# A change to a kernel

A Trainium2 kernel in raw Bass. Each change is traced through the code before it is run; then its result is given, and at the end why.

## The inputs

From the reference program:

~~~python
kernel_name = 'mk_seq_preln_d1_jaxref_r8_c82277'
_drawn_inputs = setup_inputs
def setup_inputs(seed: int=0):
    np.random.seed(seed)
    _w = jnp.asarray
    def _L0_attn_setup():
        import jax, jax.numpy as jnp
        import numpy as np
        D_ATT_IN = 128
        NUM_HEADS = 16
        D_Q = 64
        D_V = 64
        D_MODEL = 128
        def _trunc_normal(key, shape, std):
            return jax.random.truncated_normal(key, -3.0, 3.0, shape, dtype=jnp.float32) * std
        key = jax.random.key(seed)
        k_x, k_q, k_k, k_v, k_o = jax.random.split(key, 5)
        def init_w(k, out_f, in_f):
            s = np.sqrt(2.0 / (in_f + out_f))
            return _trunc_normal(k, (out_f, in_f), s)
        return {'in_features': jax.random.normal(k_x, (4, 256, D_ATT_IN), dtype=jnp.float32), 'w_q': init_w(k_q, NUM_HEADS * D_Q, D_ATT_IN), 'w_k': init_w(k_k, NUM_HEADS * D_Q, D_ATT_IN), 'w_v': init_w(k_v, NUM_HEADS * D_V, D_ATT_IN), 'w_o': init_w(k_o, D_MODEL, NUM_HEADS * D_V)}
    _L0_attn_in = _L0_attn_setup()
    def _L0_ffn_setup():
        import jax, jax.numpy as jnp
        import numpy as np
        E, K, D, H = (8, 2, 128, 256)
        B, S = (1, 128)
        def _grouped_swiglu(x_sorted, counts, w1, w2, w3):
            if hasattr(jax.lax, 'ragged_dot'):
                gs = counts.astype(jnp.int32)
                h = jax.nn.silu(jax.lax.ragged_dot(x_sorted, w1, gs)) * jax.lax.ragged_dot(x_sorted, w3, gs)
                return jax.lax.ragged_dot(h, w2, gs)
            pos = jnp.arange(x_sorted.shape[0])
            eid = jnp.searchsorted(jnp.cumsum(counts), pos, side='right')
            out = jnp.zeros((x_sorted.shape[0], w2.shape[-1]), x_sorted.dtype)
            for e in range(w1.shape[0]):
                xm = jnp.where((eid == e)[:, None], x_sorted, 0.0)
                he = jax.nn.silu(xm @ w1[e]) * (xm @ w3[e])
                out = out + he @ w2[e]
            return out
        key = jax.random.key(seed)
        k0, k1, k2, k3, k4 = jax.random.split(key, 5)
        sD = 1.0 / np.sqrt(D)
        sH = 1.0 / np.sqrt(H)
        return {'hidden_states': jax.random.normal(k0, (B, S, D), jnp.float32), 'gate_w': jax.random.normal(k1, (E, D), jnp.float32) * sD, 'w1': jax.random.normal(k2, (E, D, H), jnp.float32) * sD, 'w2': jax.random.normal(k3, (E, H, D), jnp.float32) * sH, 'w3': jax.random.normal(k4, (E, D, H), jnp.float32) * sD}
    _L0_ffn_in = _L0_ffn_setup()
    _d = {'L0_attn_in_features': _L0_attn_in['in_features'], 'L0_attn_w_q': _L0_attn_in['w_q'], 'L0_attn_w_k': _L0_attn_in['w_k'], 'L0_attn_w_v': _L0_attn_in['w_v'], 'L0_attn_w_o': _L0_attn_in['w_o'], 'L0_ffn_gate_w': _L0_ffn_in['gate_w'], 'L0_ffn_w1': _L0_ffn_in['w1'], 'L0_ffn_w2': _L0_ffn_in['w2'], 'L0_ffn_w3': _L0_ffn_in['w3']}
    _x0 = _d['L0_attn_in_features']
    _d['L0_attn_in_features'] = jax.random.normal(jax.random.fold_in(jax.random.key(seed), 1), (4, 1024, 128), dtype=_x0.dtype)
    del _x0
    return _d
def setup_inputs(seed=0):
    import zlib
    import numpy as np
    out = dict(_drawn_inputs(seed))
    spreads = {}
    factors = {}
    for name, (base, spread) in spreads.items():
        noise = np.random.default_rng([zlib.crc32(name.encode()), seed]).standard_normal(out[name].shape)
        drawn = base * np.exp(spread * noise) if base else spread * noise
        out[name] = jnp.asarray(drawn.astype(out[name].dtype))
    for name, factor in factors.items():
        out[name] = (out[name] * factor).astype(out[name].dtype)
    return out
~~~

## The kernel

This version passes the check below. Parts that the changes do not touch are left out, as marked.

~~~python
from contextlib import ExitStack
import numpy as np
import concourse.bass as bass
from concourse import mybir
P = 128
B, S, D = 4, 1024, 128
E, H, K = 8, 256, 2
F_ATT = 1024
EPS = 1e-5
N_TOK = B * S
QT = S // P
PAIR = 2
# ... lines 13 to 19 stand in the diff
ROW = D + 4
COL_DEST, COL_W = D, D + 1
STRETCH = N_TOK + P
LANES = 8
# ... lines 24 to 29 stand in the diff
IN_RANGE = "counts add up to K * N_TOK, and the expert number of a list entry is clamped to E - 1"
WIDE = 2 * H + H // P * D
LIST0 = 4
XT_LEAD, TV_LEAD, S_LEAD = 3, 2, 1
STAT1_LEAD, NORM1_LEAD, STAT1_GROUP = 9, 4, 4
PV_LAG, X1_LAG, NORM2_LAG, X2T_LAG, L_LAG, TOP_LAG = 1, 2, 3, 4, 5, 6
ROUTE_LAG, RANK_LAG, PLACE_LAG = 6, 7, 8
def build(nc, x, w_q, w_k, w_v, w_o, gate_w, w1, w2, w3, out):
    f32, bf16 = mybir.dt.float32, mybir.dt.bfloat16
    i32, u32 = mybir.dt.int32, mybir.dt.uint32
    ALU, ACT, AX = mybir.AluOpType, mybir.ActivationFunctionType, mybir.AxisListType
    ds = bass.ds
    xs = nc.dram_tensor("expert_rows", (XS_ROWS, ROW), f32, kind="Internal").ap()
    yb = nc.dram_tensor("choice_rows", (YB_ROWS, D), f32, kind="Internal").ap()
    ctx = ExitStack()
    with ctx:
        def sb(name, shape, dt=f32):
            return ctx.enter_context(nc.sbuf_tensor(name, shape, dt))
        def pb(name):
            return ctx.enter_context(nc.psum_tensor(name, [P, 512], f32))
        def sem(name):
            return ctx.enter_context(nc.semaphore(name))
        X = sb("X", [P, N_TILES, D])
# ... lines 53 to 61 left out
        before = sb("before", [P, P], bf16)
        onesb = sb("onesb", [P, P], bf16)
        halves = sb("halves", [P, STAT1_GROUP])
        iota8 = sb("iota8", [P, E])
        stretch0 = sb("stretch0", [P, E])
# ... lines 67 to 77 left out
        rows = sb("rows", [P, ROWS_RING, K, ROW])
        top, topi = sb("top", [P, N_TILES, 8]), sb("topi", [P, N_TILES, 8], u32)
        dlog, elog = sb("dlog", [P, N_TILES, 8]), sb("elog", [P, N_TILES, 8])
        esum, einv = sb("esum", [P, N_TILES]), sb("einv", [P, N_TILES])
        hot = sb("hot", [P, N_TILES, K, E], bf16)
# ... lines 83 to 95 stand in the diff
        xt = sb("xt", [P, LANES, ROW])
        xTs = sb("xTs", [P, 2, P])
        sil, g = sb("sil", [P, 2, H]), sb("g", [P, 2, H])
        gTs = sb("gTs", [P, 2, H])
        ysb, ydest = sb("ysb", [P, LANES, D]), sb("ydest", [P, LANES], u32)
# ... lines 101 to 104 left out
        pS = [ctx.enter_context(nc.psum_tensor(f"scores{i}", [P, 1024], f32)) for i in range(2)]
        pT, (pM, pO) = [pb("turned0"), pb("turned1")], [pb("mixed"), pb("weighed")]
        bank = [pS[0][:, 0:512], pS[0][:, 512:], pS[1][:, 0:512], pS[1][:, 512:], *pT, pM, pO]
        x_head, x_mid, x_tail = sem("x_head"), sem("x_mid"), sem("x_tail")
        wqk_in, wv_in, wo_in, gw_in, w_in = sem("wqk_in"), sem("wv_in"), sem("wo_in"), sem("gw_in"), sem("w_in")
        const0, ident_rdy, consts, pads_rdy = sem("const0"), sem("ident_rdy"), sem("consts"), sem("pads_rdy")
        A_mm, woT_mm, M_mm, gwT_mm = sem("A_mm"), sem("woT_mm"), sem("M_mm"), sem("gwT_mm")
        A_rdy, woT_rdy, M_rdy, gwT_rdy = sem("A_rdy"), sem("woT_rdy"), sem("M_rdy"), sem("gwT_rdy")
        bn1_rdy, mv1_rdy, ve1_rdy, rstd1_rdy = sem("bn1_rdy"), sem("mv1_rdy"), sem("ve1_rdy"), sem("rstd1_rdy")
        bn2_rdy, mv2_rdy, ve2_rdy, rstd2_rdy = sem("bn2_rdy"), sem("mv2_rdy"), sem("ve2_rdy"), sem("rstd2_rdy")
        xn_rdy, xx_mm, xx_ev, tl_mm, tl_ev = sem("xn_rdy"), sem("xx_mm"), sem("xx_ev"), sem("tl_mm"), sem("tl_ev")
        s_mm, max_rdy, p_rdy = sem("s_mm"), sem("max_rdy"), sem("p_rdy")
        pt_mm, pt_ev, pv_mm, rinv_rdy, x1_rdy = sem("pt_mm"), sem("pt_ev"), sem("pv_mm"), sem("rinv_rdy"), sem("x1_rdy")
        x2_rdy, top_rdy, topi_rdy = sem("x2_rdy"), sem("top_rdy"), sem("topi_rdy")
        dlog_rdy, elog_rdy, hot_rdy, chosen_rdy = sem("dlog_rdy"), sem("elog_rdy"), sem("hot_rdy"), sem("chosen_rdy")
        newc_rdy, seen_rdy, rank_mm, place_rdy, picked_rdy = sem("newc_rdy"), sem("seen_rdy"), sem("rank_mm"), sem("place_rdy"), sem("picked_rdy")
# ... lines 121 to 134 stand in the diff
            return u % NU // PAIR + 1
        def keys_of(u):
            return u // NU * NU + u % PAIR, u
        def chunks(u):
            return sum(-(-blocks(v) // 4) for v in range(u))
        def token_tile(u):
            return u // NU * NU + (u % PAIR) * QT + u % NU // PAIR
        def group_at(s, lag):
            return next((gr for gr, (a, n) in enumerate(GROUPS) if a + n - 1 + lag == s), None)
        def wait(eng, semaphore, count):
            if count > 0:
                eng.wait_ge(semaphore, count)
        def has_xx(s):
            return is_tile(s + XT_LEAD) or is_tile(s - X2T_LAG)
        def has_tl(s):
            return is_tile(s + TV_LEAD) or is_tile(s - L_LAG)
        def n_xx(s):
            return sum(has_xx(z) for z in range(-XT_LEAD, s + 1))
# ... lines 153 to 167 stand in the diff
            Xv = X[:, :, :].rearrange("p (b i) d -> p b i d", b=B)
            for b in range(PAIR):
                sp.dma_start(Xv[:, b, 0:2, :], xv[:, b, 0:2, :]).then_inc(x_head, 16)
            sp.dma_start(wq_sb, w_q.rearrange("(p c) i -> p c i", p=P)).then_inc(wqk_in, 16)
            sp.dma_start(wk_sb, w_k.rearrange("(p c) i -> p c i", p=P)).then_inc(wqk_in, 16)
            sp.dma_start(wo_sb, w_o).then_inc(wo_in, 16)
            sp.dma_start(wv_sb, w_v.rearrange("(p c) i -> p c i", p=P)).then_inc(wv_in, 16)
            sp.dma_start(gw_sb[:, :], gate_w).then_inc(gw_in, 16)
            for b in range(PAIR):
                sp.dma_start(Xv[:, b, 2:QT, :], xv[:, b, 2:QT, :]).then_inc(x_mid, 16)
            for b in range(PAIR, B):
                sp.dma_start(Xv[:, b, :, :], xv[:, b, :, :]).then_inc(x_tail, 16)
            sp.wait_ge(A_mm, 1)
            sp.wait_ge(M_mm, 1)
            sp.dma_start(WE[:, :, 0:H], w1.rearrange("e p h -> p e h")).then_inc(w_in, 16)
            sp.dma_start(WE[:, :, H:2 * H], w3.rearrange("e p h -> p e h")).then_inc(w_in, 16)
            for c in range(H // P):
                sp.dma_start(WE[:, :, 2 * H + c * D:2 * H + (c + 1) * D],
                             w2.rearrange("e (t p) d -> p t e d", p=P)[:, c]).then_inc(w_in, 16)
# ... lines 187 to 207 stand in the diff
            yv = yb[0:K * N_TOK, :].rearrange("(k c i p) d -> p k c i d", k=K, c=NF, i=FIN)
            ov = out.rearrange("b (c i p) d -> (b c) p i d", c=NF // B, i=FIN)
            def fetch(c):
                for k in range(K):
                    sp.dma_start(yf[:, c % ZF, k, :, :], yv[:, k, c, :, :]).then_inc(yf_in[c % ZF], 16)
            for c in range(ZF):
                fetch(c)
            for c in range(NF):
                sp.wait_ge(sum1, c + 1)
                sp.dma_start(ov[c], X[:, c * FIN:(c + 1) * FIN, :]).then_inc(out_done, 16)
                if c + ZF < NF:
                    fetch(c + ZF)
            sp.wait_ge(out_done, 16 * NF)
        @block.gpsimd
        def _(pool):
# ... lines 223 to 239 left out
            def more_constants():
# ... lines 241 to 249 left out
                nc.gpsimd.memset(seen[:, 0, :], 0.0).then_inc(consts, 1)
                for k in range(K):
                    nc.gpsimd.iota(dests[:, :, :, :, k].bitcast(u32), [[NU * P, B // PAIR], [S, PAIR], [P, QT]],
                                   base=k * N_TOK, channel_multiplier=1).then_inc(consts, 1)
                nc.gpsimd.iota(iota8[:, :], [[1, E]], base=0, channel_multiplier=0,
                               allow_small_or_imprecise_dtypes=True).then_inc(pads_rdy, 1)
                nc.gpsimd.iota(stretch0[:, :], [[STRETCH, E]], base=0, channel_multiplier=0,
                               allow_small_or_imprecise_dtypes=True).then_inc(pads_rdy, 1)
# ... lines 258 to 267 stand in the diff
                if (u, k) == (GROUPS[gr][0], 0):
                    pool.wait_ge(row_rdy, gr + 1)
# ... lines 270 to 275 stand in the diff
                if is_tile(u) and u % STAT1_GROUP == STAT1_GROUP - 1:
                    rstd_1(u - STAT1_GROUP + 1)
                if u == STAT1_GROUP - 1:
                    more_constants()
                if is_tile(s - X1_LAG):
                    rstd_2(s - X1_LAG)
                gr = group_at(s, PLACE_LAG)
# ... lines 283 to 301 stand in the diff
        def _(pe):
            mm = nc.tensor.matmul
            def transposes(s):
                if has_tl(s - 1):
                    pe.wait_ge(tl_ev, n_tl(s - 1))
                else:
                    wait(pe, xx_ev, n_xx(s - 1))
                gr = group_at(s - 1, RANK_LAG)
                if gr is not None:
                    pe.wait_ge(place_rdy, gr + 1)
                u, v = s + XT_LEAD, s - X2T_LAG
                if is_tile(u):
                    pe.wait_ge(xn_rdy, u + 1)
                    i = nc.tensor.transpose(pM[:, 0:P], xn[:, u % 4, :], identf[:, :])
                if is_tile(v):
                    pe.wait_ge(x2_rdy, v + 1)
                    i = nc.tensor.transpose(pM[:, P:2 * P], rows[:, v % ROWS_RING, 0, 0:D], identf[:, :])
                i.then_inc(xx_mm, 1)
            def scores(u):
                pe.wait_ge(tl_ev, n_tl(u - TV_LEAD))
                k0, w = keys_of(u)[0], blocks(u) * P
                for c in range(0, w, 512):
                    n = min(512, w - c) // P
                    first = k0 + PAIR * (c // P)
                    keys = XX[:, first:first + PAIR * (n - 1) + 1:PAIR, :]
                    mm(pS[u % 2][:, c:c + n * P], TL[:, u, 0:P], keys, start=True, stop=c + 512 < w)
                mm(pS[u % 2][:, w - P:w], identb[:, :], maskb[:, :], start=False, stop=True).then_inc(s_mm, 1)
            def projections(s):
                pe.wait_ge(xx_ev, n_xx(s))
                if not has_xx(s):
                    wait(pe, tl_ev, n_tl(s - 1))
                    gr = group_at(s - 1, RANK_LAG)
                    if gr is not None:
                        pe.wait_ge(place_rdy, gr + 1)
                u, v = s + TV_LEAD, s - L_LAG
                if is_tile(u):
                    mm(pM[:, 0:P], A_sb[:, :], XX[:, u, :], start=True, stop=True)
                    i = mm(pM[:, P:2 * P], XX[:, u, :], M_sb[:, :], start=True, stop=True)
                if is_tile(v):
                    i = mm(pM[:, 2 * P:2 * P + E], XX[:, N_TILES + v % 4, :], gwT[:, :], start=True, stop=True)
                i.then_inc(tl_mm, 1)
            def turn(u):
                pe.wait_ge(p_rdy, u + 1)
                for c in range(chunks(u + 1) - chunks(u)):
                    n = chunks(u) + c
                    wait(pe, pt_ev, n - 1)
                    for kt in range(4 * c, min(4 * c + 4, blocks(u))):
                        i = nc.tensor.transpose(pT[n % 2][:, kt % 4 * P:(kt % 4 + 1) * P],
                                                Pr[:, u % 2, kt * P:(kt + 1) * P], identf[:, :])
                    i.then_inc(pt_mm, 1)
            def ranks(gr):
                a, n = GROUPS[gr]
                pe.wait_ge(chosen_rdy, gr + 1)
# ... lines 355 to 360 stand in the diff
                       start=False, stop=False)
                mm(R_, before[:, :], chosen[:, a:a + n, :], start=False, stop=True).then_inc(rank_mm, 1)
            def weigh(u):
                pe.wait_ge(pt_ev, chunks(u + 1))
                wait(pe, x1_rdy, u)
                for kt in range(blocks(u)):
                    i = mm(pO[:, 0:D], PT[:, u % 2, kt * P:(kt + 1) * P], TL[:, keys_of(u)[0] + PAIR * kt, P:2 * P],
                           start=kt == 0, stop=kt == blocks(u) - 1)
                i.then_inc(pv_mm, 1)
# ... lines 370 to 382 left out
            for c in range(FC):
                i = mm(pS[1][:, 0:P], wv_sb[:, c, :], woT[:, c, :], start=c == 0, stop=c == FC - 1)
            i.then_inc(M_mm, 1)
            pe.wait_ge(gw_in, 16)
            nc.tensor.transpose(pO[:, 0:E], gw_sb[:, :], identf[0:E, 0:E]).then_inc(gwT_mm, 1)
            pe.wait_ge(A_rdy, 1)
# ... lines 389 to 412 stand in the diff
            def up(m, j, w):
                t = m * LANES + j
                pe.wait_ge(xT_rdy, t + 1)
                mm(bank[2 + j % 2], xTs[:, j % 2, :], WB[:, ds(w, 2 * H)], start=True, stop=True).then_inc(h_mm, 1)
            def turn_g(m, j):
                t = m * LANES + j
                pe.wait_ge(g_rdy, t + 1)
                for c in range(H // P):
                    i = nc.tensor.transpose(bank[4 + j % 2][:, c * P:(c + 1) * P], g[:, j % 2, c * P:(c + 1) * P],
                                            identf[:, :])
                i.then_inc(gT_mm, 1)
# ... lines 424 to 454 stand in the diff
                down(M_TILES - 1, j, w[LIST0 + j])
        @block.scalar
        def _(act):
            copy = nc.scalar.activation
            def out_xx(s):
# ... lines 460 to 463 left out
                copy(XX[:, to[0]:to[-1] + 1:max(to[-1] - to[0], 1), :],
                     pM[:, lo:lo + len(to) * P].rearrange("p (a b) -> p a b", b=P), ACT.Copy).then_inc(xx_ev, 1)
            def out_tl(s):
                act.wait_ge(tl_mm, n_tl(s))
                lo, hi = 0 if is_tile(s + TV_LEAD) else 2 * P, 2 * P + E if is_tile(s - L_LAG) else 2 * P
                copy(TL[:, s + TV_LEAD, lo:hi], pM[:, lo:hi], ACT.Copy).then_inc(tl_ev, 1)
            def out_pt(u):
                for c in range(chunks(u + 1) - chunks(u)):
                    n = chunks(u) + c
                    w = (min(4 * c + 4, blocks(u)) - 4 * c) * P
                    act.wait_ge(pt_mm, n + 1)
                    copy(PT[:, u % 2, 4 * c * P:4 * c * P + w], pT[n % 2][:, 0:w], ACT.Copy).then_inc(pt_ev, 1)
            def exps(u):
                w = blocks(u) * P
# ... lines 478 to 483 stand in the diff
                if s == -XT_LEAD:
                    act.wait_ge(A_mm, 1)
                    copy(A_sb[:, :], pS[0][:, 0:P], ACT.Copy, scale=float(F_ATT) ** -0.5).then_inc(A_rdy, 1)
                if has_tl(s):
# ... lines 488 to 490 left out
                if is_tile(s + S_LEAD):
                    exps(s + S_LEAD)
                gr = group_at(s, ROUTE_LAG)
                if gr is not None:
# ... lines 495 to 511 stand in the diff
                    out_g(m + (j - 1) // LANES, (j - 1) % LANES)
            out_g(M_TILES - 1, LANES - 1)
        @block.vector
        def _(dve):
            v = nc.vector
            def stats1(u):
                v.bn_stats(bn1[:, u, :], X[:, token_tile(u), :]).then_inc(bn1_rdy, 1)
# ... lines 519 to 521 left out
            def norm1(u):
                dve.wait_ge(rstd1_rdy, u // STAT1_GROUP + 1)
                wait(dve, xx_mm, n_xx(u - 4 - XT_LEAD) if u >= 4 else 0)
                v.tensor_scalar(xn[:, u % 4, :], X[:, token_tile(u), :], mv1[:, u, 0:1], rstd1[:, u:u + 1],
                                ALU.subtract, ALU.mult).then_inc(xn_rdy, 1)
# ... lines 527 to 533 left out
            def attend(u):
                dve.wait_ge(rinv_rdy, u + 1)
                dve.wait_ge(pv_mm, u + 1)
                v.scalar_tensor_tensor(out=X[:, token_tile(u), :], in0=pO[:, 0:D], scalar=rinv[:, u:u + 1],
                                       in1=X[:, token_tile(u), :], op0=ALU.mult, op1=ALU.add).then_inc(x1_rdy, 1)
            def stats2(u):
                dve.wait_ge(x1_rdy, u + 1)
                v.bn_stats(bn2[:, u, :], X[:, token_tile(u), :]).then_inc(bn2_rdy, 1)
            def aggregate2(u):
                dve.wait_ge(bn2_rdy, u + 1)
# ... lines 544 to 551 stand in the diff
                                mv2[:, u, 0:1], rstd2[:, u:u + 1], ALU.subtract, ALU.mult).then_inc(x2_rdy, 1)
            def top_values(u):
                dve.wait_ge(tl_ev, n_tl(u + L_LAG))
                v.max(top[:, u, :], TL[:, u + L_LAG + TV_LEAD, 2 * P:]).then_inc(top_rdy, 1)
# ... lines 556 to 558 left out
            def route(gr):
# ... lines 560 to 565 left out
                v.tensor_tensor(dlog[:, t, :], top[:, t, :], top[:, t, 0:1].to_broadcast([P, n, 8]),
                                ALU.subtract).then_inc(dlog_rdy, 1)
                dve.wait_ge(hot_rdy, gr + 1)
                v.tensor_tensor(chosen[:, t, :], hot[:, t, 0, :], hot[:, t, 1, :], ALU.add).then_inc(chosen_rdy, 1)
                dve.wait_ge(chosen_rdy, gr + 1)
                with nc.allow_low_precision("counts of at most 4"):
                    v.tensor_reduce(newc[:, gr, :], chosen[:, t, :].rearrange("p a e -> p e a"), AX.X,
                                    ALU.add).then_inc(newc_rdy, 1)
                dve.wait_ge(newc_rdy, gr + 1)
                v.tensor_tensor(seen[:, gr + 1, :], seen[:, gr, :], newc[:, gr, :], ALU.add).then_inc(seen_rdy, 1)
# ... lines 576 to 581 stand in the diff
                a, n = GROUPS[gr]
                t = slice(a, a + n)
                r = slice(a % ROWS_RING, a % ROWS_RING + n)
                dve.wait_ge(place_rdy, gr + 1)
                v.tensor_tensor(picked[:, gr % 2, 0:n, :, :], hot[:, t, :, :],
                                place[:, t, :].unsqueeze(2).to_broadcast([P, n, K, E]),
                                ALU.mult).then_inc(picked_rdy, 1)
                dve.wait_ge(elog_rdy, gr + 1)
                v.tensor_reduce(esum[:, t], elog[:, t, :], AX.X, ALU.add).then_inc(esum_rdy, 1)
# ... lines 591 to 595 left out
                v.reciprocal(einv[:, t], esum[:, t]).then_inc(einv_rdy, 1)
                dve.wait_ge(picked_rdy, gr + 1)
                with nc.allow_low_precision("row numbers, exact in float32"):
                    v.tensor_reduce(slots[:, t, :], picked[:, gr % 2, 0:n, :, :], AX.X, ALU.add)
# ... lines 600 to 605 stand in the diff
                    places(group_at(s, PLACE_LAG))
                if is_tile(u2):
                    inverse(u2)
                if is_tile(u1):
# ... lines 610 to 634 left out
                if s == -NORM1_LEAD:
# ... lines 636 to 641 left out
                    dve.wait_ge(gwT_mm, 1)
                    v.tensor_copy(gwT[:, :], pO[:, 0:E]).then_inc(gwT_rdy, 1)
                    dve.wait_ge(pads_rdy, N_PADS)
                if group_at(s, ROUTE_LAG) is not None:
# ... lines 646 to 701 stand in the diff
                Xc = X[:, c * FIN:(c + 1) * FIN, :]
                dve.wait_ge(yf_in[c % ZF], 16 * K * (c // ZF + 1))
                v.tensor_tensor(Xc, Xc, yf[:, c % ZF, 0, :, :], ALU.add).then_inc(sum0, 1)
                dve.wait_ge(sum0, c + 1)
                v.tensor_tensor(Xc, Xc, yf[:, c % ZF, 1, :, :], ALU.add).then_inc(sum1, 1)
# ... lines 707 to 722 left out
~~~

## The check

Each version is built for the chip and then run in the instruction-level simulator with its race detector on. The run must end, and the outputs must be finite and agree with the reference within bounds. A version can fail by a data race, a semaphore race, a deadlock, NaN or inf, wrong values, a read of memory that it has not written, or a refusal by the build. The simulator fills memory that was never written with NaN and refuses most reads of bytes that still belong to an earlier tile. The race detector takes semaphore waits and drains, with what follows from them, as order. Queue order serves between TensorE's matmuls and transposes, except in the row-tile case below; on another engine it does not order a compute instruction's write after an earlier compute instruction's read, whatever the distance. It also counts as data races, when nothing orders them, two engines on one PSUM bank and 32-partition quadrant, reads included; two matmuls from different row tiles of one tiling mode into one bank and quadrant; and two Pool instructions in which different Q7 cores both read or both write the same 16 partitions, the cores being counted from each operand's start partition. A wait on an engine's compute instruction covers its earlier compute instructions. Most reads of SBUF or PSUM bytes last written under another tensor's name are refused, padding included.

## Change 1, to the kernel above

~~~diff
--- before.py
+++ after.py
@@ -13,7 +13,8 @@
 NU = PAIR * QT
 N_TILES = B * QT
 FC = F_ATT // P
-GROUPS = [(a, 4) for a in range(0, N_TILES - 4, 4)] + [(N_TILES - 4, 2), (N_TILES - 2, 2)]
+GROUPS = [(a, 4) for a in range(0, N_TILES - 8, 4)] + [(N_TILES - 8, 8)]
+MOST = max(n for _, n in GROUPS)
 NG = len(GROUPS)
 ROWS_RING = 16
 GROUPS_OF = {a + n: gr for gr, (a, n) in enumerate(GROUPS) for n in range(GROUPS[gr][1])}
@@ -24,6 +25,12 @@
 MOST_TILES = (K * N_TOK + E * (P - 1)) // P
 NT = -(-MOST_TILES // LANES) * LANES
 SPARE = NT - K * N_TOK // P
+HALF = 4
+ROWS_HALF = K * P * sum(n for _, n in GROUPS[:HALF + 1])
+NT0 = (ROWS_HALF - E * (P - 1)) // P // LANES * LANES
+LISTS = [(0, NT0), (NT0, NT)]
+N_PARTS = 5
+M0 = NT0 // LANES
 XS_ROWS = E * STRETCH + SPARE * P
 YB_ROWS = K * N_TOK + (E + SPARE) * P
 MASK = -3.0e38
@@ -83,13 +90,16 @@
         chosen = sb("chosen", [P, N_TILES, E], bf16)
         newc, seen = sb("newc", [P, NG, E], bf16), sb("seen", [P, NG + 1, E], bf16)
         place = sb("place", [P, N_TILES, E])
-        picked = sb("picked", [P, 2, 4, K, E])
+        picked = sb("picked", [P, 2, MOST, K, E])
         slots = sb("slots", [P, N_TILES, K], u32)
-        cnt, cnti = sb("cnt", [1, E]), sb("cnti", [1, E], i32)
-        nti, ntf, zero8, ntcum = sb("nti", [1, E], i32), sb("ntf", [1, E]), sb("zero8", [1, E]), sb("ntcum", [1, E])
+        cnt, cnti, ntiles = sb("cnt", [1, 2, E]), sb("cnti", [1, 2, E], i32), sb("ntiles", [1, 2, E], i32)
+        ntf, zero8 = sb("ntf", [1, 2, E]), sb("zero8", [1, E])
+        cum = sb("cum", [1, 2, E + 1])
+        taken = sb("taken", [1, 2, E + 1])
+        new, jump, step = (sb(n, [1, 2, E]) for n in ("new", "jump", "step"))
         pad0 = sb("pad0", [1, E], i32)
         iotat = sb("iotat", [1, NT])
-        past, pastn = sb("past", [1, NT, E]), sb("pastn", [1, NT, E])
+        past, pasts = sb("past", [1, NT, E]), sb("pasts", [1, NT, E])
         e_of, s_of, i_of, r_of = (sb(n, [1, NT]) for n in ("e_of", "s_of", "i_of", "r_of"))
         row0, wcol = sb("row0", [1, NT], i32), sb("wcol", [1, LIST0 + NT], i32)
         padrows = sb("padrows", [P, E + SPARE, ROW])
@@ -121,14 +131,14 @@
         esum_rdy, einv_rdy, row_rdy = sem("esum_rdy"), sem("einv_rdy"), sem("row_rdy")
         scattered = [sem(f"scattered{gr}") for gr in range(NG)]
         held = sem("held")
-        cnt_mm, listing, list_rdy, padded = sem("cnt_mm"), sem("listing"), sem("list_rdy"), sem("padded")
+        listing, list_rdy, pad0_rdy, padded = sem("listing"), sem("list_rdy"), sem("pad0_rdy"), sem("padded")
         xt_in = [sem(f"xt_in{j}") for j in range(LANES)]
         y_out = [sem(f"y_out{j}") for j in range(LANES)]
         xT_mm, xT_rdy, h_mm, sil_rdy, g_rdy = sem("xT_mm"), sem("xT_rdy"), sem("h_mm"), sem("sil_rdy"), sem("g_rdy")
         gT_mm, gT_rdy, y_mm, y_rdy = sem("gT_mm"), sem("gT_rdy"), sem("y_mm"), sem("y_rdy")
         yf_in = [sem(f"yf_in{j}") for j in range(ZF)]
         sum0, sum1, out_done = sem("sum0"), sem("sum1"), sem("out_done")
-        N_CONST, N_PADS, M_TILES = 6 + K, 8, NT // LANES
+        N_CONST, N_PADS, M_TILES = 6 + K, 10, NT // LANES
         def is_tile(u):
             return 0 <= u < N_TILES
         def blocks(u):
@@ -153,15 +163,11 @@
         def n_tl(s):
             return sum(has_tl(z) for z in range(-TV_LEAD, s + 1))
         LAST_SLOT = N_TILES - 1 + PLACE_LAG
+        assert LAST_SLOT + 1 - N_TILES == LANES
+        FIRST_STORE = N_TILES + 3
+        def product_bank(m, j):
+            return pO if isinstance(m, int) and m == 0 else bank[6 + j % 2]
         block = ctx.enter_context(nc.Block())
-        def pad(eng, experts):
-            eng.wait_ge(pads_rdy, N_PADS)
-            eng.wait_ge(list_rdy, 1)
-            _, starts = nc.values_load_multi_w_load_instructions(
-                pad0[0:1, experts[0]:experts[-1] + 1], engines=[eng.engine], min_val=0, max_val=XS_ROWS - P,
-                skip_runtime_bounds_check_because=IN_RANGE)
-            for e, r in zip(experts, starts):
-                eng.dma_start(xs[ds(r, P), :], padrows[:, e, :]).then_inc(padded, 16)
         @block.sync
         def _(sp):
             xv = x.rearrange("b (i p) d -> p b i d", p=P)
@@ -187,21 +193,33 @@
             sp.wait_ge(pads_rdy, N_PADS)
             sp.dma_start(xs[E * STRETCH:XS_ROWS, :].rearrange("(j p) c -> p j c", p=P),
                          padrows[:, E:, :]).then_inc(padded, 16)
-            pad(sp, range(E // 2))
-            for gr in range(NG):
-                sp.wait_ge(scattered[gr], 16 * K * GROUPS[gr][1])
-            sp.wait_ge(padded, 16 * (E + 1))
-            sp.wait_ge(list_rdy, 2)
             def load(m):
                 _, firsts = nc.values_load_multi_w_load_instructions(
                     row0[0:1, ds(m * LANES, LANES)], engines=[sp.engine], min_val=0, max_val=XS_ROWS - P,
                     skip_runtime_bounds_check_because=IN_RANGE)
                 for j, r in enumerate(firsts):
-                    if not isinstance(m, int):
+                    if not isinstance(m, int) or m >= 1:
                         sp.wait_ge(y_rdy, m * LANES + j - LANES + 1)
                     sp.dma_start(xt[:, j, :], xs[ds(r, P), :]).then_inc(xt_in[j], 16)
+            def rows_of(groups):
+                for gr in groups:
+                    sp.wait_ge(scattered[gr], 16 * K * GROUPS[gr][1])
+            rows_of(range(HALF + 1))
+            sp.wait_ge(list_rdy, 1)
             load(0)
-            with sp.Fori(1, M_TILES) as m:
+            with sp.Fori(1, M0 - 1) as m:
+                load(m)
+            sp.wait_ge(pad0_rdy, 1)
+            _, starts = nc.values_load_multi_w_load_instructions(
+                pad0[0:1, :], engines=[sp.engine], min_val=0, max_val=XS_ROWS - P,
+                skip_runtime_bounds_check_because=IN_RANGE)
+            for e, r in enumerate(starts):
+                sp.dma_start(xs[ds(r, P), :], padrows[:, e, :]).then_inc(padded, 16)
+            load(M0 - 1)
+            rows_of(range(HALF + 1, NG))
+            sp.wait_ge(padded, 16 * (E + 1))
+            sp.wait_ge(list_rdy, 2)
+            with sp.Fori(M0, M_TILES) as m:
                 load(m)
             for j in range(LANES):
                 sp.wait_ge(y_out[j], 16 * M_TILES)
@@ -258,10 +276,12 @@
                 nc.gpsimd.iota(iotat[:, :], [[1, NT]], base=0, channel_multiplier=0,
                                allow_small_or_imprecise_dtypes=True).then_inc(pads_rdy, 1)
                 nc.gpsimd.memset(zero8[:, :], 0.0).then_inc(pads_rdy, 1)
+                nc.gpsimd.memset(cum[:, :, :], 0.0).then_inc(pads_rdy, 1)
+                nc.gpsimd.memset(taken[:, :, :], 0.0).then_inc(pads_rdy, 1)
                 nc.gpsimd.memset(wcol[:, 0:LIST0].bitcast(f32), 0.0).then_inc(pads_rdy, 1)
                 nc.gpsimd.memset(rows[:, :, :, D:ROW], 0.0).then_inc(pads_rdy, 1)
                 nc.gpsimd.memset(padrows[:, :, :], 0.0).then_inc(pads_rdy, 1)
-                pool.wait_ge(pads_rdy, 7)
+                pool.wait_ge(pads_rdy, N_PADS - 1)
                 nc.gpsimd.iota(padrows[:, :, COL_DEST].bitcast(u32), [[P, E + SPARE]], base=K * N_TOK,
                                channel_multiplier=1).then_inc(pads_rdy, 1)
             def scatter(gr, u, k):
@@ -270,6 +290,13 @@
                 nc.gpsimd.indirect_dma_start(
                     xs, bass.IndirectOffsetOnAxis(ap=slots[:, u, k:k + 1], axis=0),
                     rows[:, u % ROWS_RING, k, :], None).then_inc(scattered[gr], 16)
+            def store(m, j):
+                pool.wait_ge(y_rdy, m * LANES + j + 1)
+                if not isinstance(m, int):
+                    pool.sem_inc(held, 1)
+                nc.gpsimd.indirect_dma_start(
+                    yb, bass.IndirectOffsetOnAxis(ap=ydest[:, j:j + 1], axis=0),
+                    ysb[:, j, :], None).then_inc(y_out[j], 16)
             waiting, room = [], 0.0
             for s in range(-STAT1_LEAD, LAST_SLOT + 1):
                 u = s + STAT1_LEAD
@@ -283,19 +310,17 @@
                 if gr is not None:
                     a, n = GROUPS[gr]
                     waiting += [(gr, v, k) for v in range(a, a + n) for k in range(K)]
-                room = min(room + (0.55 * blocks(s) + 0.3 if is_tile(s) else 0.0), 2.0)
+                room = min(room + (0.55 * blocks(s) + 0.3 if is_tile(s) else 1.0 if s > 0 else 0.0), 3.0)
                 while waiting and room >= 1:
                     scatter(*waiting.pop(0))
                     room -= 1
-            for item in waiting:
-                scatter(*item)
-            def store(m, j):
-                pool.wait_ge(y_rdy, m * LANES + j + 1)
-                pool.sem_inc(held, 1)
-                nc.gpsimd.indirect_dma_start(
-                    yb, bass.IndirectOffsetOnAxis(ap=ydest[:, j:j + 1], axis=0),
-                    ysb[:, j, :], None).then_inc(y_out[j], 16)
-            with pool.Fori(0, M_TILES) as m:
+                if s >= FIRST_STORE:
+                    store(0, s - FIRST_STORE)
+            for t in range(LAST_SLOT + 1 - FIRST_STORE, NT0):
+                store(t // LANES, t % LANES)
+                if waiting:
+                    scatter(*waiting.pop(0))
+            with pool.Fori(M0, M_TILES) as m:
                 for j in range(LANES):
                     store(m, j)
         @block.tensor
@@ -355,6 +380,9 @@
                 wait(pe, seen_rdy, gr)
                 pe.wait_ge(tl_ev, n_tl(a + n - 1 + RANK_LAG))
                 R_ = pM[:, 0:n * E].rearrange("p (a e) -> p a e", a=n)
+                if gr in (HALF, NG - 1):
+                    pe.wait_ge(seen_rdy, gr + 1)
+                    mm(pM[:, n * E:(n + 1) * E], onesb[:, :], seen[:, gr + 1, :], start=True, stop=True)
                 mm(R_, onesb[:, :], seen[:, gr:gr + 1, :].to_broadcast([P, n, E]), start=True, stop=False)
                 for b in range(n - 1):
                     mm(R_[:, b + 1:, :], onesb[:, :], chosen[:, a + b:a + b + 1, :].to_broadcast([P, n - 1 - b, E]),
@@ -389,24 +417,6 @@
             pe.wait_ge(M_rdy, 1)
             pe.wait_ge(gwT_rdy, 1)
             pe.wait_ge(consts, N_CONST)
-            for s in range(-XT_LEAD, LAST_SLOT):
-                if has_xx(s) and s > -XT_LEAD:
-                    transposes(s)
-                if is_tile(s + S_LEAD):
-                    scores(s + S_LEAD)
-                if has_tl(s):
-                    projections(s)
-                if is_tile(s):
-                    turn(s)
-                if group_at(s, RANK_LAG) is not None:
-                    ranks(group_at(s, RANK_LAG))
-                if is_tile(s - PV_LAG):
-                    weigh(s - PV_LAG)
-            pe.wait_ge(seen_rdy, NG)
-            pe.wait_ge(place_rdy, NG)
-            mm(pM[:, 0:E], onesb[:, :], seen[:, NG, :], start=True, stop=True).then_inc(cnt_mm, 1)
-            pe.wait_ge(list_rdy, 2)
-            pe.wait_ge(w_in, 16 * (2 + H // P))
             def turn_x(m, j):
                 pe.wait_ge(xt_in[j], 16 * (m + 1))
                 nc.tensor.transpose(bank[j % 2][:, 0:P], xt[:, j, 0:D], identf[:, :]).then_inc(xT_mm, 1)
@@ -424,31 +434,62 @@
             def down(m, j, w):
                 t = m * LANES + j
                 pe.wait_ge(gT_rdy, t + 1)
+                if isinstance(m, int) and m == 0:
+                    wait(pe, y_rdy, t)
+                    if t == 0:
+                        pe.wait_ge(x1_rdy, N_TILES)
                 for c in range(H // P):
-                    i = mm(bank[6 + j % 2][:, 0:D], gTs[:, j % 2, c * P:(c + 1) * P],
+                    i = mm(product_bank(m, j)[:, 0:D], gTs[:, j % 2, c * P:(c + 1) * P],
                            WB[:, ds(w + (2 * H + c * D), D)],
                            start=c == 0, stop=c == H // P - 1)
                 i.then_inc(y_mm, 1)
-            def body(m):
-                static = isinstance(m, int)
+            def weights_of(m):
                 _, w = nc.values_load_multi_w_load_instructions(
                     wcol[0:1, ds(m * LANES, LIST0 + LANES)], engines=[pe.engine], min_val=0,
                     max_val=(E - 1) * WIDE, skip_runtime_bounds_check_because=IN_RANGE)
+                return w
+            def step(m, j, w):
+                static, t = isinstance(m, int), m * LANES + j
+                up(m, j, w[LIST0 + j])
+                if not static or t + 1 < NT:
+                    turn_x(m + (j + 1) // LANES, (j + 1) % LANES)
+                if not static or t >= 1:
+                    turn_g(m + (j - 1) // LANES, (j - 1) % LANES)
+                if not static or t >= 2:
+                    down(m + (j - 2) // LANES, (j - 2) % LANES, w[LIST0 + j - 2])
+            for s in range(-XT_LEAD, LAST_SLOT + 1):
+                if has_xx(s) and s > -XT_LEAD:
+                    transposes(s)
+                if is_tile(s + S_LEAD):
+                    scores(s + S_LEAD)
+                if has_tl(s):
+                    projections(s)
+                if is_tile(s):
+                    turn(s)
+                if group_at(s, RANK_LAG) is not None:
+                    ranks(group_at(s, RANK_LAG))
+                if is_tile(s - PV_LAG):
+                    weigh(s - PV_LAG)
+                if s == N_TILES:
+                    pe.wait_ge(list_rdy, 1)
+                    w = weights_of(0)
+                    pe.wait_ge(w_in, 16 * (2 + H // P))
+                    turn_x(0, 0)
+                if s >= N_TILES:
+                    step(0, s - N_TILES, w)
+            pe.wait_ge(place_rdy, NG)
+            with pe.Fori(1, M0) as m:
+                w = weights_of(m)
                 for j in range(LANES):
-                    t = m * LANES + j
-                    up(m, j, w[LIST0 + j])
-                    if not static or t + 1 < NT:
-                        turn_x(m + (j + 1) // LANES, (j + 1) % LANES)
-                    if not static or t >= 1:
-                        turn_g(m + (j - 1) // LANES, (j - 1) % LANES)
-                    if not static or t >= 2:
-                        down(m + (j - 2) // LANES, (j - 2) % LANES, w[LIST0 + j - 2])
-                return w
-            turn_x(0, 0)
-            body(0)
-            with pe.Fori(1, M_TILES - 1) as m:
-                body(m)
-            w = body(M_TILES - 1)
+                    step(m, j, w)
+            pe.wait_ge(list_rdy, 2)
+            with pe.Fori(M0, M_TILES - 1) as m:
+                w = weights_of(m)
+                for j in range(LANES):
+                    step(m, j, w)
+            w = weights_of(M_TILES - 1)
+            for j in range(LANES):
+                step(M_TILES - 1, j, w)
             turn_g(M_TILES - 1, LANES - 1)
             for j in range(LANES - 2, LANES):
                 pe.wait_ge(y_rdy, NT - LANES + j - 1)
@@ -478,6 +519,12 @@
                 act.wait_ge(max_rdy, u + 1)
                 copy(Pr[:, u % 2, 0:w], pS[u % 2][:, 0:w], ACT.Exp, bias=negmax[:, u:u + 1], scale=1.0,
                      accum_out=rowsum[:, u:u + 1]).then_inc(p_rdy, 1)
+            def silu(m, j):
+                act.wait_ge(h_mm, m * LANES + j + 1)
+                copy(sil[:, j % 2, :], bank[2 + j % 2][:, 0:H], ACT.Silu).then_inc(sil_rdy, 1)
+            def out_g(m, j):
+                act.wait_ge(gT_mm, m * LANES + j + 1)
+                copy(gTs[:, j % 2, :], bank[4 + j % 2][:, 0:H], ACT.Copy).then_inc(gT_rdy, 1)
             for s in range(-XT_LEAD, LAST_SLOT + 1):
                 if has_xx(s):
                     out_xx(s)
@@ -495,17 +542,11 @@
                     a, n = GROUPS[gr]
                     act.wait_ge(dlog_rdy, gr + 1)
                     copy(elog[:, a:a + n, :], dlog[:, a:a + n, :], ACT.Exp).then_inc(elog_rdy, 1)
-            pad(act, range(E // 2, E))
-            def silu(m, j):
-                act.wait_ge(h_mm, m * LANES + j + 1)
-                copy(sil[:, j % 2, :], bank[2 + j % 2][:, 0:H], ACT.Silu).then_inc(sil_rdy, 1)
-            def out_g(m, j):
-                act.wait_ge(gT_mm, m * LANES + j + 1)
-                copy(gTs[:, j % 2, :], bank[4 + j % 2][:, 0:H], ACT.Copy).then_inc(gT_rdy, 1)
-            silu(0, 0)
-            for j in range(1, LANES):
-                silu(0, j)
-                out_g(0, j - 1)
+                if s >= N_TILES:
+                    j = s - N_TILES
+                    silu(0, j)
+                    if j >= 1:
+                        out_g(0, j - 1)
             with act.Fori(1, M_TILES) as m:
                 for j in range(LANES):
                     silu(m, j)
@@ -544,8 +585,8 @@
                 v.bn_aggr(mv2[:, u, :], bn2[:, u, :]).then_inc(mv2_rdy, 1)
             def norm2(u):
                 dve.wait_ge(rstd2_rdy, u + 1)
-                if u >= ROWS_RING and u == GROUPS[GROUPS_OF[u]][0]:
-                    gr = GROUPS_OF[u - ROWS_RING]
+                gr = GROUPS_OF.get(u - ROWS_RING)
+                if gr is not None and u - ROWS_RING == GROUPS[gr][0]:
                     dve.wait_ge(scattered[gr], 16 * K * GROUPS[gr][1])
                 v.tensor_scalar(rows[:, u % ROWS_RING, :, 0:D],
                                 X[:, token_tile(u):token_tile(u) + 1, :].to_broadcast([P, K, D]),
@@ -576,6 +617,8 @@
             def places(gr):
                 a, n = GROUPS[gr]
                 dve.wait_ge(rank_mm, gr + 1)
+                if gr in (HALF, NG - 1):
+                    link(v.tensor_copy(cnt[:, gr // (NG - 1), :], pM[0:1, n * E:(n + 1) * E]))
                 v.tensor_tensor(place[:, a:a + n, :], pM[:, 0:n * E].rearrange("p (a e) -> p a e", a=n),
                                 stretch0[:, :].unsqueeze(1).to_broadcast([P, n, E]), ALU.add).then_inc(place_rdy, 1)
             def place_rows(gr):
@@ -600,6 +643,66 @@
                 dve.wait_ge(einv_rdy, gr + 1)
                 v.tensor_tensor(rows[:, r, :, COL_W], elog[:, t, 0:K], einv[:, t].unsqueeze(2).to_broadcast([P, n, K]),
                                 ALU.mult).then_inc(row_rdy, 1)
+            n_link = [0]
+            def link(i):
+                n_link[0] += 1
+                i.then_inc(listing, 1)
+                dve.wait_ge(listing, n_link[0])
+            def list_tiles(l, part):
+                t0, t1 = LISTS[l]
+                n, t = t1 - t0, slice(t0, t1)
+                if part == 0:
+                    if l == 1:
+                        v.tensor_tensor(pad0[:, :], cnt[:, l, :], stretch0[0:1, :], ALU.add).then_inc(pad0_rdy, 1)
+                    link(v.tensor_scalar(cnti[:, l, :], cnt[:, l, :], float(l * (P - 1)), None, ALU.add))
+                    link(v.tensor_scalar(ntiles[:, l, :], cnti[:, l, :], P.bit_length() - 1, None, ALU.logical_shift_right))
+                    link(v.tensor_copy(ntf[:, l, :], ntiles[:, l, :]))
+                elif part == 1:
+                    link(v.tensor_tensor(new[:, l, :], ntf[:, l, :], taken[:, l, 0:E], ALU.subtract))
+                    link(v.tensor_tensor_scan(cum[:, l, 1:], new[:, l, :], zero8[:, :], 0.0, ALU.add, ALU.add))
+                    if l == 0:
+                        link(v.tensor_scalar(cum[:, l, 1:], cum[:, l, 1:], float(n), None, ALU.min))
+                        link(v.tensor_tensor(taken[:, 1, 0:E], cum[:, l, 1:], cum[:, l, 0:E], ALU.subtract))
+                elif part == 2:
+                    held_by_list = taken[:, 1, 0:E] if l == 0 else new[:, l, :]
+                    v.tensor_tensor(past[:, t, :], cum[:, l, 1:].unsqueeze(1).to_broadcast([1, n, E]),
+                                    iotat[:, 0:n].unsqueeze(2).to_broadcast([1, n, E]), ALU.is_le)
+                    link(v.tensor_tensor(jump[:, l, :], taken[:, l, 1:], taken[:, l, 0:E], ALU.subtract))
+                    link(v.tensor_tensor(step[:, l, :], jump[:, l, :], held_by_list, ALU.subtract))
+                    link(v.tensor_tensor(pasts[:, t, :], past[:, t, :],
+                                         step[:, l, :].unsqueeze(1).to_broadcast([1, n, E]), ALU.mult))
+                elif part == 3:
+                    v.tensor_reduce(e_of[:, t], past[:, t, :], AX.X, ALU.add)
+                    link(v.tensor_reduce(s_of[:, t], pasts[:, t, :], AX.X, ALU.add))
+                else:
+                    v.tensor_scalar(wcol[:, LIST0 + t0:LIST0 + t1], e_of[:, t], float(E - 1), float(WIDE),
+                                    ALU.min, ALU.mult)
+                    link(v.scalar_tensor_tensor(out=i_of[:, t], in0=s_of[:, t], scalar=taken[:, l, 0:1],
+                                                in1=iotat[:, 0:n], op0=ALU.add, op1=ALU.add))
+                    link(v.tensor_scalar(r_of[:, t], i_of[:, t], float(P), None, ALU.mult))
+                    v.scalar_tensor_tensor(out=row0[:, t], in0=e_of[:, t], scalar=float(STRETCH), in1=r_of[:, t],
+                                           op0=ALU.mult, op1=ALU.add).then_inc(list_rdy, 1)
+            def out_x(m, j):
+                dve.wait_ge(xT_mm, m * LANES + j + 1)
+                v.tensor_copy(xTs[:, j % 2, :], bank[j % 2][:, 0:P]).then_inc(xT_rdy, 1)
+            def gated(m, j):
+                dve.wait_ge(sil_rdy, m * LANES + j + 1)
+                v.tensor_tensor(g[:, j % 2, :], sil[:, j % 2, :], bank[2 + j % 2][:, H:2 * H],
+                                ALU.mult).then_inc(g_rdy, 1)
+            def weighted(m, j):
+                if not isinstance(m, int) or m >= 1:
+                    dve.wait_ge(y_out[j], 16 * m)
+                v.tensor_copy(ydest[:, j:j + 1], xt[:, j, COL_DEST:COL_DEST + 1].bitcast(u32))
+                dve.wait_ge(y_mm, m * LANES + j + 1)
+                v.tensor_scalar(ysb[:, j, :], product_bank(m, j)[:, 0:D], xt[:, j, COL_W:COL_W + 1], None,
+                                ALU.mult).then_inc(y_rdy, 1)
+            def tile_step(m, j):
+                static = isinstance(m, int)
+                if not static or m * LANES + j + 1 < NT:
+                    out_x(m + (j + 1) // LANES, (j + 1) % LANES)
+                gated(m, j)
+                if not static or m * LANES + j >= 2:
+                    weighted(m + (j - 2) // LANES, (j - 2) % LANES)
             for s in range(-STAT1_LEAD, LAST_SLOT + 1):
                 u1, u2 = s + STAT1_LEAD, s - X1_LAG
                 if group_at(s, PLACE_LAG) is not None:
@@ -646,56 +749,22 @@
                     route(group_at(s, ROUTE_LAG))
                 if group_at(s, PLACE_LAG) is not None:
                     place_rows(group_at(s, PLACE_LAG))
-            n_link = [0]
-            def link(i):
-                n_link[0] += 1
-                i.then_inc(listing, 1)
-                dve.wait_ge(listing, n_link[0])
-            dve.wait_ge(cnt_mm, 1)
-            link(v.tensor_copy(cnt[:, :], pM[0:1, 0:E]))
-            v.tensor_tensor(pad0[:, :], cnt[:, :], stretch0[0:1, :], ALU.add).then_inc(list_rdy, 1)
-            link(v.tensor_scalar(cnti[:, :], cnt[:, :], float(P - 1), None, ALU.add))
-            link(v.tensor_scalar(nti[:, :], cnti[:, :], P.bit_length() - 1, None, ALU.logical_shift_right))
-            link(v.tensor_copy(ntf[:, :], nti[:, :]))
-            link(v.tensor_tensor_scan(ntcum[:, :], ntf[:, :], zero8[:, :], 0.0, ALU.add, ALU.add))
-            link(v.tensor_tensor(past[:, :, :], ntcum[:, :].unsqueeze(1).to_broadcast([1, NT, E]),
-                                 iotat[:, :].unsqueeze(2).to_broadcast([1, NT, E]), ALU.is_le))
-            link(v.tensor_tensor(pastn[:, :, :], past[:, :, :], ntf[:, :].unsqueeze(1).to_broadcast([1, NT, E]), ALU.mult))
-            v.tensor_reduce(e_of[:, :], past[:, :, :], AX.X, ALU.add)
-            link(v.tensor_reduce(s_of[:, :], pastn[:, :, :], AX.X, ALU.add))
-            v.tensor_scalar(wcol[:, LIST0:], e_of[:, :], float(E - 1), float(WIDE), ALU.min, ALU.mult)
-            link(v.tensor_tensor(i_of[:, :], iotat[:, :], s_of[:, :], ALU.subtract))
-            link(v.tensor_scalar(r_of[:, :], i_of[:, :], float(P), None, ALU.mult))
-            v.scalar_tensor_tensor(out=row0[:, :], in0=e_of[:, :], scalar=float(STRETCH), in1=r_of[:, :],
-                                   op0=ALU.mult, op1=ALU.add).then_inc(list_rdy, 1)
-            def out_x(m, j):
-                dve.wait_ge(xT_mm, m * LANES + j + 1)
-                v.tensor_copy(xTs[:, j % 2, :], bank[j % 2][:, 0:P]).then_inc(xT_rdy, 1)
-            def gated(m, j):
-                dve.wait_ge(sil_rdy, m * LANES + j + 1)
-                v.tensor_tensor(g[:, j % 2, :], sil[:, j % 2, :], bank[2 + j % 2][:, H:2 * H],
-                                ALU.mult).then_inc(g_rdy, 1)
-            def weighted(m, j):
-                if not isinstance(m, int) or m >= 1:
-                    dve.wait_ge(y_out[j], 16 * m)
-                v.tensor_copy(ydest[:, j:j + 1], xt[:, j, COL_DEST:COL_DEST + 1].bitcast(u32))
-                dve.wait_ge(y_mm, m * LANES + j + 1)
-                v.tensor_scalar(ysb[:, j, :], bank[6 + j % 2][:, 0:D], xt[:, j, COL_W:COL_W + 1], None,
-                                ALU.mult).then_inc(y_rdy, 1)
-            def body(m):
-                static = isinstance(m, int)
+                part = s - (GROUPS[HALF][0] + GROUPS[HALF][1] - 1 + PLACE_LAG)
+                if 0 <= part < N_PARTS:
+                    list_tiles(0, part)
+                if s == N_TILES:
+                    out_x(0, 0)
+                if s >= N_TILES:
+                    tile_step(0, s - N_TILES)
+            for j in range(LANES):
+                tile_step(1, j)
+                if j < N_PARTS:
+                    list_tiles(1, j)
+            with dve.Fori(2, M_TILES - 1) as m:
                 for j in range(LANES):
-                    if not static or m * LANES + j + 1 < NT:
-                        out_x(m + (j + 1) // LANES, (j + 1) % LANES)
-                    gated(m, j)
-                    if not static or m * LANES + j >= 2:
-                        weighted(m + (j - 2) // LANES, (j - 2) % LANES)
-            out_x(0, 0)
-            body(0)
-            body(1)
-            with dve.Fori(2, M_TILES - 1) as m:
-                body(m)
-            body(M_TILES - 1)
+                    tile_step(m, j)
+            for j in range(LANES):
+                tile_step(M_TILES - 1, j)
             for j in range(LANES - 2, LANES):
                 weighted(M_TILES - 1, j)
             for c in range(NF):
~~~

### Trace

1. Hunks in order.
   - GROUPS ends in one group (24, 8). MOST, HALF, NT0, LISTS and M0 are new.
   - `picked`, `cnt`, `ntf` and others are resized. `cum`, `taken`, `new`, `jump`, `step` and `pasts` are new.
   - `cnt_mm` goes, `pad0_rdy` comes, and N_PADS becomes 10.
   - `product_bank` is new, and `pad` goes.
   - SP loads the first lists before all scatters are done.
   - Pool gets two memsets and starts stores at slot 35.
   - `ranks` adds a count product in pM. PE interleaves the steps of m = 0 with slots 32 to 39, then runs Fori(1, M0) and Fori(M0, 8).
   - ACT interleaves `silu` and `out_g`.
   - DVE has two lists, tile_step(0, .) in the slots, static tile_step(1, .), then Fori(2, 8).

2. Constants. N_TILES = 32 and GROUPS = (0,4)...(20,4),(24,8), so NG = 7. ROWS_HALF = 2*128*20 = 5120, and NT0 = (5120-1016)//128 = 32, already a multiple of 8. MOST_TILES = 71, NT = 72, SPARE = 8, M0 = 4, M_TILES = 9. LAST_SLOT = 39, so the assert 40-32 == 8 holds. FIRST_STORE = 35.

3. Does a ring of 16 rows suit the group of 8? 24 % 16 = 8, so the slice is 8:16 and does not wrap. `norm2(u)` waits when u-16 is 0, 4, 8 or 12, on scattered[0..3]. Every reused row is covered.

4. Count product in `ranks`. For gr = 4, n*E = 32, so columns 32:40 of pM are used. For gr = 6 they are 64:72. It reads seen[:, gr+1, :] after `pe.wait_ge(seen_rdy, gr + 1)`. R_ then begins with start=True over other columns. That clears written bits but not data (the Trainium skill's PSUM page), and the count product is already complete. `places` copies it after rank_mm, and `link` waits for the copy. place_rdy comes later on DVE, so for gr = 4 the guard in `transposes` covers this read too, and for gr = 6 `pe.wait_ge(place_rdy, NG)` does.

5. Banks in the overlap. turn_x(0, 0) at s = 32 writes pS[0]. turn(31) waited p_rdy 32, so the exps have finished reading pS. turn_g(0, 0) at s = 33 writes pT[0], and weigh(31) at s = 32 waited for pt_ev of every chunk. down(0, 0) at s = 34 waits x1_rdy 32 before it writes pO. Later downs with integer m = 0 wait `y_rdy, t`, which frees the single bank pO. These places close.

6. List 0. Its parts run at s = 27 to 31, since 16+4-1+8 = 27. list_rdy 1 arrives in slot 31, and PE waits for it at s = 32. weights_of(3) reads wcol up to column 36, and list 0 wrote 4:36. List 1 writes from column 36 on, so the two are disjoint. `cum` and `taken` are zeroed by Pool, and their first entries are therefore written. The outstanding `past` write is covered by the following link waits on the same engine.

7. Can SP and Pool wait on each other? SP waits for the scatters of groups 5 and 6 after load(3). Pool issues one waiting scatter after each store t = 5, 6, and so on. At most 16 scatters belong to group 6, so with a small remainder they are out well before store(30), which needs tile 32. load(3) needs pad0_rdy, issued after tile_step(1, 0). That step needs only tiles up to 9, from load(1). No cycle appears.

8. The hand-over from m = 0 to m = 1 on PE. The static slots run step(0, 0) to step(0, 7), and the last one issues down(0, 5). Tiles 6 and 7 fall in `with pe.Fori(1, M0) as m`. step(m, 0, w) calls down(m + (0-2)//8, 6), that is down(m-1, 6), where m is a run-time value. `isinstance(m, int) and m == 0` is false, so product_bank returns bank[6 + 6 % 2] = bank[6] = pM. The line `pe.wait_ge(place_rdy, NG)` makes pM free. step(m, 1, w) calls down(m-1, 7), which takes bank[7] = pO.

9. The same tiles on DVE. tile_step(1, j) is in a Python loop. At j = 0 it calls weighted(1 + (0-2)//8, 6) = weighted(0, 6) with integer m = 0. product_bank returns pO. Tile 6's product is in pM while DVE reads pO, which holds tile 5's product or tile 7's. Tile 7 uses pO on both sides.

10. Is the DVE read of pO for tile 6 ordered against the PE write of pO for tile 7? The read starts after y_mm 7. Before down(m-1, 7), PE step(1, 1) waits for the following:
    - xT_rdy 10, from out_x(1, 1), the first item of tile_step(1, 0).
    - xt_in[2] at 32, whose load waits y_rdy 3.
    - g_rdy 9, from gated(1, 0), second in tile_step(1, 0).
    - gT_rdy 8, from ACT after g_rdy 8.

    weighted(0, 6) comes third in tile_step(1, 0), after both DVE increments that PE needs. The wait `wait(pe, y_rdy, t)` is skipped because m is not an integer there. DVE waits only for y_mm 7, and the write is the one that raises y_mm to 8. Neither side orders the other.

11. In an ordinary pair of banks, down(7) would need only weighted(5), which precedes out_x(1, 1) on DVE. That explains why the loop waits suffice elsewhere. Here the reader sits one tile closer in the same bank. It is also TensorE against VectorE on one PSUM bank and quadrant, which the Trainium skill's PSUM page gives as a collision.

12. Weighing. The mismatch in steps 8 and 9 is certain. It produces an unordered read and write of pO, and also wrong rows for tile 6. The missing order exists on every schedule, and the detector meets it at tile 7, long before outputs are compared. No earlier fault was found. The forecast is a data race on pO, with wrong values behind it.

Verdict before the run: it fails with a data race (chance of passing: 4 in 100).

### Result

The version failed with a data race.

~~~text
PsumBankConflict: PSUM bank conflict (core 0): PE WRITE(weighed) and the earlier DVE READ(weighed) both use PSUM bank 7, partitions 0-31, and nothing orders them: the earlier instruction is DVE instruction #499 and engine PE is only synchronized with DVE instructions through #497.
Prior Instruction I-4484 : DVE TensorScalarPtr wait:S[y_mm]>=7 out=[dt.float32@ysb_set+768:[[1024, 128], [1, 128]]] in=[dt.float32@weighed_set:[[512, 128], [1, 128]], dt.float32@xt_set+921:[[1056, 128], [1, 1]]] op0=AluOpType.mult reverse0=False op1=AluOpType.bypass reverse1=False apply_transpose=False is_tensor_scalar_addr=False is_scalar_tensor_tensor=False is_tensor_tensor_scan=False negate_second_output=False  update:S[y_rdy]++1
Current Instruction I-2325 :  PE Matmult out=[dt.float32@weighed_set:[[512, 128], [1, 128]]] in=[dt.float32@WB_set:R[PE_tmp_2323][[6144, 128], [1, 128]], dt.float32@gTs_set+256:[[512, 128], [1, 128]]] start_tensor_calc=True stop_tensor_calc=False tile_size=(128, 128) tile_position=(0, 0) 
~~~

## Trying a fix

Steps 8 to 10 found it. The earlier DVE read, y_mm>=7 from weighed, is weighted(0, 6); the PE write from gTs_set+256 is tile 7's down. Tile 6 belongs in pM on both engines. PE is synchronized only through #497, before read #499.

~~~diff
--- before.py
+++ after.py
@@ -167,5 +167,5 @@
         FIRST_STORE = N_TILES + 3
         def product_bank(m, j):
-            return pO if isinstance(m, int) and m == 0 else bank[6 + j % 2]
+            return pO if isinstance(m, int) and m == 0 and j < LANES - 2 else bank[6 + j % 2]
         block = ctx.enter_context(nc.Block())
         @block.sync
~~~

DVE now reads tile 6 in pM and tile 7 in pO, where PE's Fori writes them; tiles 0 to 5 stay in pO. Before down of tile 7, PE's wait for xT_rdy 10 covers weighted(0, 5). Before tile 8, xT_rdy 11 covers weighted(0, 6). place_rdy frees pM. No count or space changes. The remaining risk is a fault that the early stop hid, in the second list or the overlapped scatters; the recount finds none. Chance of passing: 85 in 100.

The patched version passed the check.

The pass confirms that no access to `pO` or `pM` is left unordered in the simulator and that the outputs agree with the reference; the patched version was not run on a chip. The patch cures the fault: both engines now pick the same bank for every tile. It adds no wait and keeps the whole overlap. The same choice could be made in `down` and `weighted`, which call `product_bank`.

## Why change 1 failed

The deciding rule comes from the message and from the Trainium skill's PSUM page: two engines on one bank and quadrant need an order. Before the change both engines took `bank[6 + j % 2]` for every tile, whatever the kind of `m`, and the waits in the loop and around it, such as PE's `y_rdy` waits for the last two tiles, ordered each reuse of a bank.

A chip would be harmed too: DVE takes another tile's product for tile 6 whatever the timing, and an overlap would be a bank collision.

The trace in hindsight. The forecast of the trace was right, and steps 8 to 10 decided it.

Step 7 is right that `store(30)` needs tile 32: it waits for `y_rdy` 31, and on PE `down` for tile 30 comes after `up` for tile 32 in the same `step`. Its finding of no cycle stands, and the patched version confirms it in the simulator.

The wrong values for tile 6, the second fault named, follow from the code, but the failing run stopped before outputs were compared. The patched version does not have them, since both sides use `pM` for tile 6.

To carry over. When a helper picks a PSUM bank or a wait by `isinstance(m, int)`, check for each tile that the producing and the consuming engine, whatever kind of index each reaches it with, get the same bank and that each reuse of it is ordered, above all where one engine peels an iteration that another runs in a loop.
